# A change to a kernel

A Trainium2 kernel in raw Bass. Each change is traced through the code before it is run; then its result is given, and at the end why.

## The inputs

From the reference program:

~~~python
kernel_name = 'mk_gnn_preln_d4_gnn_r16_8eb32e'
~~~

The reference program's inputs, by name, type and shape:

~~~text
x: float32 [3125, 256]
src: int32 [103125]
dst: int32 [103125]
edge_type_64: int32 [103125]
edge_type_8: int32 [103125]
node_type_4: int32 [3125]
L0_gnn_k_linears: float32 [4, 256, 256]
L0_gnn_q_linears: float32 [4, 256, 256]
L0_gnn_v_linears: float32 [4, 256, 256]
L0_gnn_a_linears: float32 [4, 256, 256]
L0_gnn_relation_att: float32 [8, 4, 64, 64]
L0_gnn_relation_msg: float32 [8, 4, 64, 64]
L0_gnn_relation_pri: float32 [8, 4]
L0_gnn_skip: float32 [4]
L1_gnn_weight: float32 [256, 256]
L1_gnn_attn_l: float32 [4, 64]
L1_gnn_attn_r: float32 [4, 64]
L2_gnn_W_gc: float32 [256, 256]
L2_gnn_b_gc: float32 [256]
L2_gnn_W_res: float32 [256, 256]
L2_gnn_b_res: float32 [256]
L2_gnn_Wg: float32 [256, 64]
L2_gnn_bg: float32 [64]
L2_gnn_w1: float32 [64, 256, 512]
L2_gnn_b1: float32 [64, 512]
L2_gnn_w2: float32 [64, 512, 256]
L2_gnn_b2: float32 [64, 256]
L2_gnn_gamma: float32 [256]
L2_gnn_beta: float32 [256]
L3_gnn_query_emb: float32 [256]
L3_gnn_Wq: float32 [256, 256]
L3_gnn_bq: float32 [256]
L3_gnn_Wk: float32 [256, 256]
L3_gnn_bk: float32 [256]
L3_gnn_Wv: float32 [256, 256]
L3_gnn_bv: float32 [256]
L3_gnn_rel_w: float32 [64, 64]
L3_gnn_Wo: float32 [256, 256]
L3_gnn_bo: float32 [256]
L3_gnn_gamma: float32 [256]
L3_gnn_beta: float32 [256]
~~~

## The kernel

This version passes the check below. Parts that the changes do not touch are left out, as marked.

~~~python
import concourse.bass as bass
from concourse import mybir
from contextlib import ExitStack, contextmanager
F32, BF16, I32, U32 = mybir.dt.float32, mybir.dt.bfloat16, mybir.dt.int32, mybir.dt.uint32
ALU, ACT, AX = mybir.AluOpType, mybir.ActivationFunctionType, mybir.AxisListType
P = 128
N, E, D = 3125, 103125, 256
H, DK = 4, 64
NT, R8, R64 = 4, 8, 64
NB = -(-N // P)
NBP = NB + 1
NP = NBP * P
G = 4
SL = 4
EW = P * G
EP = E + EW
NI = -(-(E // EW + NB + 1) // SL) * SL
EC = 125
ER = E // EC
PAD_DST = 4000.0
BIG = float(2 ** 100)
HV = DK + 1
EX, HID, CAP = 64, 512, 1024
# ... lines 24 to 26 left out
class Stage:
    def __init__(self, nc, name):
        self.nc, self.name, self.ctx, self.sems = nc, name, ExitStack(), []
    def sb(self, name, shape, dt=F32):
        return self.ctx.enter_context(self.nc.sbuf_tensor(f"{self.name}_{name}", shape, dt))
    def ps(self, name, shape, dt=F32):
        return self.ctx.enter_context(self.nc.psum_tensor(f"{self.name}_{name}", shape, dt))
    def sem(self, name):
        s = self.nc.alloc_semaphore(f"{self.name}_{name}")
        self.sems.append(s)
        return s
    def sems_of(self, name, k):
        return [self.sem(f"{name}{i}") for i in range(k)]
# ... lines 40 to 50 left out
def rows(t, start, count=P):
    return t[bass.ds(start, count), :]
def prepare(nc, A, T, K):
    with Stage(nc, "prep") as S:
# ... lines 55 to 58 left out
        rec = S.sb("rec", [EC, ER, 4], I32)
# ... lines 60 to 69 left out
        ones = S.sb("ones", [P, 1])
# ... lines 71 to 98 left out
        stored, mask_built, sig_done = S.sem("stored"), S.sem("mask_built"), S.sem("sig_done")
        consts, cnt_built, off_ps, nit_built, ist_ps = (S.sem(x) for x in ("consts", "cnt_built", "off_ps", "nit_built", "ist_ps"))
# ... lines 101 to 185 left out
        def _(dve):
            dve.memset(zb[:, :], 0.0)
            dve.wait_ge(edges_in, 64)
            recf = rec[:, :, :].bitcast(F32)
# ... lines 190 to 206 left out
            dve.tensor_tensor(mask[:, :, 1, :], mask[:, :, 0, :], sig[:, :].unsqueeze(1).to_broadcast([P, NBP, NT]), ALU.mult).then_inc(mask_built, 1)
            dve.wait_ge(consts, 1)
            dve.wait_ge(off_ps, 1)
            dve.tensor_copy(off[:, :], pOff[0:NBP, 0:2])
            dve.tensor_copy(stepj[:, :], stepi[:, :].bitcast(I32))
# ... lines 212 to 218 stand in the diff
            dve.tensor_scalar(stepj[:, :], stepj[:, :], cb[:, 0:1], 0.0, ALU.is_lt, ALU.add, accum_out=nit[:, 0:1])
            dve.drain()
# ... lines 221 to 260 left out
            def onehots(u, c0, free, n):
                if free is not None:
                    dve.wait_ge(oh_used[u], free)
                for out, w, v in ((ohl, P, lof), (ohh, NBP, hif)):
                    last = dve.tensor_tensor(out[:, u, :, :], K["iota"][0:EC, 0:w].unsqueeze(1).to_broadcast([EC, HG, w]),
                                             v[:, bass.ds(c0, HG)].unsqueeze(2).to_broadcast([EC, HG, w]), ALU.is_equal)
                last.then_inc(oh_built[u], 1)
# ... lines 268 to 278 left out
def at_least(eng, sem, count):
    if not isinstance(count, int) or count > 0:
        eng.wait_ge(sem, count)
# ... lines 282 to 285 left out
def snap(eng, v):
    return v if isinstance(v, int) else eng.snap(v)
def normalise(nc, dve, x, stats, mv, out, var_ready, root_ready, n):
# ... lines 289 to 294 left out
    dve.tensor_scalar(out, x, mv[:, 0:1], mv[:, 2:3], ALU.subtract, ALU.mult)
    dve.drain()
# ... lines 297 to 302 stand in the diff
        ra = S.sb("ra", [DK, 2, R8, 2, DK])
        rk = S.sb("rk", [P, 2, R8, DK])
        rv = S.sb("rv", [P, 2, R8, DK])
        pri = S.sb("pri", [P, 2, R8])
# ... lines 307 to 309 left out
        mv = S.sb("mv", [P, 2, 4])
        h = S.sb("h", [P, 2, D])
# ... lines 312 to 317 stand in the diff
        pQ = S.ps("pQ", [P, 512])
        pKV = S.ps("pKV", [P, 4, P])
        pB = [S.ps(f"pB{j}", [P, R8, DK]) for j in range(4)]
        w_in, ra_in, rk_ps, rk_done = S.sem("w_in"), S.sem("ra_in"), S.sem("rk_ps"), S.sem("rk_done")
# ... lines 322 to 327 stand in the diff
        def _(sp):
            for hh in range(2):
                for j in range(2):
# ... lines 331 to 333 left out
                    with nc.allow_non_contiguous_dma(reason="8 x 4 numbers"):
                        sp.dma_start(pri[hh * DK:(hh + 1) * DK, j, :],
                                     A["L0_gnn_relation_pri"][:, 2 * j + hh].rearrange("(o r) -> o r", o=1).to_broadcast([DK, R8])).then_inc(ra_in, 16)
# ... lines 337 to 339 left out
            def step(i):
                n = snap(sp, i + 1)
                for u in range(2):
                    at_least(sp, x_used[u], i)
                    r = snap(sp, (2 * i + u) * P)
                    sp.dma_start(x[:, u, :], rows(T["x0"], r)).then_inc(x_in[u], 16)
                    sp.dma_start(mk[:, u, :], rows(T["tmask"], r)).then_inc(x_in[u], 16)
# ... lines 347 to 353 stand in the diff
            for u in range(2):
                sp.wait_ge(tab_out[u], 32 * (NBP // 2))
        @block.vector
        def _(dve):
# ... lines 358 to 364 left out
            def step(i):
                n, n32 = snap(dve, i + 1), snap(dve, (i + 1) * 32)
                for u in range(2):
                    dve.wait_ge(x_in[u], n32)
                    normalise(nc, dve, x[:, u, :], st[:, u, :], mv[:, u, :], h[:, u, :], var_ready[u], root_ready[u], n)
                    at_least(dve, t_ps[u], i)
                    for t in range(NT):
# ... lines 372 to 377 stand in the diff
            pe.wait_ge(ra_in, 16 * 12)
            for j in range(2):
                for r in range(R8):
# ... lines 381 to 408 left out
        def _(act):
            def step(i):
# ... lines 411 to 413 left out
                for u in range(2):
# ... lines 415 to 420 stand in the diff
                    for c in range(8):
                        k, hd = c // 4, c % 4
                        act.wait_ge(big_ps, snap(act, (2 * i + u) * 8 + c + 1))
                        act.activation(tab[:, u, :, k, hd * DK:(hd + 1) * DK], pB[c % 4][:, :, :], ACT.Copy).then_inc(big_out, 1)
                    act.wait_ge(big_out, snap(act, (2 * i + u) * 8 + 8))
                    act.sem_inc(tab_ready[u], 1)
            repeat(act, NBP // 2, step)
def attention_items(nc, name, table, ridx, q, agg, T, K, rel=None):
# ... lines 429 to 501 stand in the diff
                need(sp, item_done, s, k - 1)
                sp.sem_inc(turn, 1)
# ... lines 504 to 515 stand in the diff
                at_least(sp, stored[ps], before)
                sp.sem_inc(turn, 1)
                sp.dma_start(agg[bass.ds(b0, P), :], acc[:, s, :, :].rearrange("p h c -> p (h c)")).then_inc(stored[s], 16)
# ... lines 519 to 521 left out
            sp.wait_ge(stored[SL - 1], 16 * KI)
        @block.gpsimd
        def _(pool):
            pool.memset(pen[:, :, 0:1], -BIG)
# ... lines 526 to 561 stand in the diff
                    key = kv[:, s, :, 0:D].rearrange("p g (h d) -> p g h d", h=H)
# ... lines 563 to 568 stand in the diff
                need(dve, s_ps, s, k)
# ... lines 570 to 596 stand in the diff
                need(dve, part_done, s, k)
# ... lines 598 to 621 stand in the diff
        def _(pe):
# ... lines 623 to 696 stand in the diff
    with Stage(nc, "l1n") as S:
# ... lines 698 to 718 left out
        w_in, wx_ready, turn = S.sem("w_in"), S.sem("wx_ready"), S.sem("turn")
        two = lambda k: S.sems_of(k, 2)
        x_in, x_used, am_ready, t_ps, aT_ready, o_ps, x1_ready = (two(k) for k in ("x_in", "x_used", "am_ready", "t_ps", "aT_ready", "o_ps", "x1_ready"))
        var_ready, root_ready, h_ready, h_ps, hT_ready, x_ps, tb_ready, stored = (
            two(k) for k in ("var_ready", "root_ready", "h_ready", "h_ps", "hT_ready", "x_ps", "tb_ready", "stored"))
# ... lines 724 to 825 left out
def layer2_nodes(nc, A, T, K):
    WX = D + 2 * H
    with Stage(nc, "l2n") as S:
# ... lines 829 to 844 left out
        two = lambda k: S.sems_of(k, 2)
        x_in, x_used, g_in, z_ready, e_ready, var_ready, root_ready, out_ready, stored = (
            two(k) for k in ("x_in", "x_used", "g_in", "z_ready", "e_ready", "var_ready", "root_ready", "out_ready", "stored"))
        turn = S.sem("turn")
# ... lines 849 to 873 left out
            def step(i):
                n64 = snap(pool, (i + 1) * 64)
                for u in range(2):
                    pool.wait_ge(x_in[u], n64)
                    pool.sem_inc(turn, 1)
                    pool.indirect_dma_start(gd[:, u, :], None, T["table1"][:, :], bass.IndirectOffsetOnAxis(ap=di[:, u, 0:1], axis=0)).then_inc(g_in[u], 16)
                    pool.indirect_dma_start(gs[:, u, :], None, T["tablel"][:, :], bass.IndirectOffsetOnAxis(ap=si[:, u, 0:1], axis=0)).then_inc(g_in[u], 16)
# ... lines 881 to 883 left out
            def step(i):
                n = snap(act, i + 1)
                for u in range(2):
                    act.wait_ge(z_ready[u], n)
                    act.activation(al[:, u, :], z[:, u, :], ACT.Exp, accum_out=sm[:, u, 0:1]).then_inc(e_ready[u], 1)
                for u in range(2):
                    root(nc, act, mv[:, u, :], K["eps"], var_ready[u], root_ready[u], n)
# ... lines 891 to 928 left out
        rec = S.sb("rec", [P, SL, G, 4], I32)
        itf = S.sb("itf", [P, SL, 4])
        row = S.sb("row", [P, SL, G, W])
        dl = S.sb("dl", [P, SL, G])
        oh = S.sb("oh", [P, SL, G, P])
        acc = S.sb("acc", [P, SL, W])
        pA = [S.ps(f"pA{j}", [P, 512]) for j in range(2)]
        many = lambda k: S.sems_of(k, SL)
        in_ready, row_ready, dl_done, oh_ready, a_ps, item_done, stored = (
            many(k) for k in ("in_ready", "row_ready", "dl_done", "oh_ready", "a_ps", "item_done", "stored"))
        consts, turn = S.sem("consts"), S.sem("turn")
        block = S.block()
        KI = NI // SL
# ... lines 942 to 950 left out
        def prv(s, k):
            return ((s - 1) % SL, k - (s == 0))
        def need(eng, sems, s, k, per=1):
            at_least(eng, sems[s], snap(eng, (k + 1) * per))
# ... lines 955 to 983 left out
            def step(s, k, i):
                need(pool, in_ready, s, k, 32)
                pool.sem_inc(turn, 1)
                for g in range(G):
                    pool.indirect_dma_start(row[:, s, g, 0:D], None, table[:, :],
                                            bass.IndirectOffsetOnAxis(ap=rec[:, s, g, 1:2], axis=0)).then_inc(row_ready[s], 16)
# ... lines 990 to 993 left out
            def onehots(s, k):
                need(dve, in_ready, s, k, 32)
                recf = rec[:, s, :, :].bitcast(F32)
                dve.tensor_scalar(dl[:, s, :], recf[:, :, 2], itf[:, s, 0:1], None, ALU.subtract).then_inc(dl_done[s], 1)
                need(dve, dl_done, s, k)
                for g in range(G):
                    last = dve.tensor_scalar(oh[:, s, g, :], K["iota"][:, :], dl[:, s, g:g + 1], None, ALU.is_equal)
                last.then_inc(oh_ready[s], 1)
# ... lines 1002 to 1015 left out
            def step(s, k, i):
                s2, k2 = (s - 2) % SL, k - (s < 2)
                need(pe, oh_ready, s, k)
                need(pe, row_ready, s, k, 16 * G)
                need(pe, item_done, s2, k2)
                for g in range(G):
                    last = pe.matmul(pA[s % 2][:, 0:W], oh[:, s, g, :], row[:, s, g, :], start=(g == 0), stop=(g == G - 1))
                last.then_inc(a_ps[s], 1)
# ... lines 1024 to 1041 left out
        oh = S.sb("oh", [P, 2, 2, EX])
# ... lines 1043 to 1052 left out
        two = lambda k: S.sems_of(k, 2)
        w_in, turn, bias_ready = S.sem("w_in"), S.sem("turn"), S.sem("bias_ready")
        x_in, x_used, deg_ready, rt_ready, mh_ready, t_ps, mT_ready, xx_ps, xx_ready = (
            two(k) for k in ("x_in", "x_used", "deg_ready", "rt_ready", "mh_ready", "t_ps", "mT_ready", "xx_ps", "xx_ready"))
        t2_ps, xT_ready, l_ps, d_ready, e_ready, m_ready, p_ps, r_ready, stored = (
            two(k) for k in ("t2_ps", "xT_ready", "l_ps", "d_ready", "e_ready", "m_ready", "p_ps", "r_ready", "stored"))
# ... lines 1059 to 1113 left out
                        dve.tensor_scalar(oh[:, u, k, :], K["iota"][:, 0:EX], ef[:, u, k:k + 1], dv[:, u, 1:2], ALU.is_equal, ALU.mult)
# ... lines 1115 to 1201 left out
        oh = S.sb("oh", [P, NBP, EX])
# ... lines 1203 to 1208 left out
        rt_in, iotas, nt_ready, ts_ps, dg_ready, sr_ps, sl_ready, stored = (
            S.sem(k) for k in ("rt_in", "iotas", "nt_ready", "ts_ps", "dg_ready", "sr_ps", "sl_ready", "stored"))
# ... lines 1211 to 1245 left out
            dve.tensor_scalar(dg[:, :], K["ident"][0:EX, 0:EX], ts[:, 0:1], float(P), ALU.mult, ALU.mult)
# ... lines 1247 to 1256 left out
                dve.tensor_tensor(oh[:, :, :], K["iota"][:, 0:EX].unsqueeze(1).to_broadcast([P, NBP, EX]), rt[:, :, k:k + 1].to_broadcast([P, NBP, EX]), ALU.is_equal)
# ... lines 1258 to 1275 left out
def dispatch(nc, A, T, K):
    with Stage(nc, "disp") as S:
        x = S.sb("x", [P, 2, D])
        sl = S.sb("sl", [P, 2, 2], I32)
        two = lambda k: S.sems_of(k, 2)
        x_in, sent = two("x_in"), two("sent")
        turn = S.sem("turn")
# ... lines 1283 to 1285 left out
            def step(i):
                for u in range(2):
                    r = snap(sp, (2 * i + u) * P)
                    at_least(sp, sent[u], snap(sp, i * 32))
                    sp.sem_inc(turn, 1)
                    sp.dma_start(x[:, u, :], rows(T["xx"], r)).then_inc(x_in[u], 16)
                    sp.dma_start(sl[:, u, :], rows(T["slot"], r)).then_inc(x_in[u], 16)
            repeat(sp, NBP // 2, step)
        @block.gpsimd
        def _(pool):
            def step(i):
                n32 = snap(pool, (i + 1) * 32)
                for u in range(2):
                    before = snap(pool, i * 32)
# ... lines 1300 to 1314 left out
def experts(nc, A, T, K):
    with Stage(nc, "exp") as S:
# ... lines 1317 to 1329 left out
        two = lambda k: S.sems_of(k, 2)
        w_in, x_ps, xT_ready, h_ps, h_ready, y_ps, y_ready, stored = (
            two(k) for k in ("w_in", "x_ps", "xT_ready", "h_ps", "h_ready", "y_ps", "y_ready", "stored"))
        turn, zeroed, dump = S.sem("turn"), S.sem("zeroed"), S.sem("dump")
# ... lines 1334 to 1392 left out
            def step(i):
                n = snap(act, i + 1)
                for u in range(2):
                    act.wait_ge(h_ps[u], n)
                    act.activation(h1[:, u, :, :], pH[u][:, :, :], ACT.Gelu).then_inc(h_ready[u], 1)
# ... lines 1398 to 1410 left out
def combine(nc, A, T, K):
    with Stage(nc, "comb") as S:
# ... lines 1413 to 1426 left out
        pM = S.ps("pM", [P, 512])
        two = lambda k: S.sems_of(k, 2)
        x_in, y_in, used = two("x_in"), two("y_in"), two("used")
        turn, c_in, m_ps, sq_ready, v_ps, v_ready, s_ready, out_ready, stored, y_all, zr = (
            S.sem(k) for k in ("turn", "c_in", "m_ps", "sq_ready", "v_ps", "v_ready", "s_ready", "out_ready", "stored", "y_all", "zr"))
# ... lines 1432 to 1439 left out
            def step(i):
                for u in range(2):
                    r = snap(sp, (2 * i + u) * P)
                    at_least(sp, used[u], i)
                    sp.sem_inc(turn, 1)
                    sp.dma_start(x[:, u, :], rows(T["xx"], r)).then_inc(x_in[u], 16)
                    sp.dma_start(sl[:, u, :], rows(T["slot"], r)).then_inc(x_in[u], 16)
                    sp.dma_start(gt[:, u, :], rows(T["gates"], r)).then_inc(x_in[u], 16)
# ... lines 1448 to 1454 left out
            def step(i):
                n48 = snap(pool, (i + 1) * 48)
                for u in range(2):
                    pool.wait_ge(x_in[u], n48)
                    pool.sem_inc(turn, 1)
                    for k in range(2):
                        pool.indirect_dma_start(ya[:, u, k, :], None, T["yslot"][:, :], bass.IndirectOffsetOnAxis(ap=sl[:, u, k:k + 1], axis=0)).then_inc(y_in[u], 16)
# ... lines 1462 to 1464 left out
            def step(i):
                n32 = snap(dve, (i + 1) * 32)
                for u in range(2):
                    dve.wait_ge(y_in[u], n32)
                    dve.scalar_tensor_tensor(out=tmp[:, u, :], in0=ya[:, u, 0, :], scalar=gt[:, u, 0:1], in1=x[:, u, :], op0=ALU.mult, op1=ALU.add)
                    dve.drain()
                    dve.scalar_tensor_tensor(out=Y[:, bass.ds((2 * i + u) * D, D)], in0=ya[:, u, 1, :], scalar=gt[:, u, 1:2], in1=tmp[:, u, :], op0=ALU.mult, op1=ALU.add)
                    dve.drain().then_inc(used[u], 1)
# ... lines 1473 to 1501 left out
        def _(pe):
            pe.wait_ge(zr, 1)
            for go, t, done in ((y_all, Y, m_ps), (sq_ready, SQ, v_ps)):
# ... lines 1505 to 1508 left out
                pe.matmul(pM[:, 0:D], K["ones"][:, :], zero[:, :], start=False, stop=True).then_inc(done, 1)
# ... lines 1510 to 1513 left out
def layer3_nodes(nc, A, T, K):
    with Stage(nc, "l3n") as S:
        w = S.sb("w", [P, 2, 3, D])
# ... lines 1517 to 1522 stand in the diff
        h = S.sb("h", [P, 2, D])
        en = S.sb("en", [P, 2, D])
        eT = S.sb("eT", [P, 2, 2, P])
        qs = S.sb("qs", [P, 2, D])
        kv = S.sb("kv", [P, 2, 2, D])
        pE = [S.ps(f"pE{u}", [P, 4, P]) for u in range(2)]
# ... lines 1529 to 1534 stand in the diff
        block = S.block()
        @block.sync
        def _(sp):
# ... lines 1538 to 1540 left out
            sp.dma_start(qe[:, :], A["L3_gnn_query_emb"].rearrange("(o n) -> o n", o=1).to_broadcast([P, D])).then_inc(w_in, 16)
            sp.dma_start(rel[:, :], A["L3_gnn_rel_w"][:, :]).then_inc(rel_in, 16)
            def step(i):
                n = snap(sp, i + 1)
                for u in range(2):
                    r = snap(sp, (2 * i + u) * P)
                    at_least(sp, en_ready[u], i)
                    sp.sem_inc(turn, 1)
                    sp.dma_start(x[:, u, :], rows(T["x3"], r)).then_inc(x_in[u], 16)
                for u in range(2):
# ... lines 1551 to 1562 stand in the diff
        @block.vector
        def _(dve):
# ... lines 1565 to 1572 stand in the diff
                    dve.wait_ge(x_in[u], n16)
                    dve.sem_inc(turn, 1)
                    at_least(dve, stored[u], snap(dve, i * 48))
                    normalise(nc, dve, x[:, u, :], st[:, u, :], mv[:, u, :], h[:, u, :], var_ready[u], root_ready[u], n)
# ... lines 1577 to 1582 stand in the diff
            pe.wait_ge(w_in, 16 * 7)
# ... lines 1584 to 1613 left out
def output(nc, A, T, K, out):
    with Stage(nc, "fin") as S:
# ... lines 1616 to 1630 left out
        pA = [S.ps(f"pA{u}", [P, 4, P]) for u in range(2)]
        pO = [S.ps(f"pO{u}", [P, 512]) for u in range(2)]
        two = lambda k: S.sems_of(k, 2)
        w_in, turn = S.sem("w_in"), S.sem("turn")
        x_in, a_ready, a_ps, aT_ready, o_ps, var_ready, root_ready, y_ready, stored = (
# ... lines 1636 to 1712 left out
        def _(act):
            def step(i, us):
                n = snap(act, i + 1)
                for u in us:
                    act.wait_ge(a_ps[u], n)
                    act.activation(aT[:, u, :, :], pA[u][:, 0:2, :], ACT.Copy).then_inc(aT_ready[u], 1)
                for u in us:
# ... lines 1720 to 1731 stand in the diff
    with ctx:
# ... lines 1733 to 1738 stand in the diff
        layer0_nodes(nc, A, T, K)
        attention_items(nc, "l0e", T["table0"], 0, T["q0"], T["agg0"], T, K)
# ... lines 1741 to 1766 left out
~~~

## The check

Each version is built for the chip and then run in the instruction-level simulator with its race detector on. The run must end, and the outputs must be finite and agree with the reference within bounds. A version can fail by a data race, a semaphore race, a deadlock, NaN or inf, wrong values, a read of memory that it has not written, or a refusal by the build. The simulator fills memory that was never written with NaN and refuses most reads of bytes that still belong to an earlier tile.

## Change 1, to the kernel above

~~~diff
--- before.py
+++ after.py
@@ -212,7 +212,9 @@
             dve.tensor_copy(bcol[:, 1:2], bcol[:, 0:1].bitcast(I32))
             dve.tensor_copy(K["iota"][:, :], K["iota"][:, :].bitcast(I32))
             dve.tensor_copy(sel[:, 0, :], itn[:, :].bitcast(I32))
-            dve.drain()
+            dve.tensor_copy(K["identb"][:, :], K["ident"][:, :])
+            dve.drain()
+            dve.tensor_copy(K["iotab"][:, :], K["iota"][:, :])
             dve.tensor_copy(itn[:, :], sel[:, 0, :])
             dve.tensor_tensor(cb[:, :], off[:, 1:2], off[:, 0:1], ALU.subtract)
             dve.drain()
@@ -297,6 +299,14 @@
 def root(nc, act, mv, eps, var_ready, root_ready, n):
     act.wait_ge(var_ready, n)
     act.activation(mv[:, 2:3], mv[:, 1:2], ACT.Sqrt, bias=eps[:, 0:1]).then_inc(root_ready, 1)
+def split3(dve, parts, rest, x):
+    dve.tensor_copy(parts[0], x)
+    dve.drain()
+    dve.tensor_tensor(rest, x, parts[0], ALU.subtract)
+    dve.drain()
+    dve.tensor_copy(parts[1], rest)
+    dve.drain()
+    dve.tensor_tensor(parts[2], rest, parts[1], ALU.subtract)
 def layer0_nodes(nc, A, T, K):
     with Stage(nc, "l0n") as S:
         wq, wk, wv = (S.sb(f"w{c}", [P, NT, 2, D]) for c in "qkv")
@@ -312,6 +322,8 @@
         hm = S.sb("hm", [P, 2, NT, D])
         hT = S.sb("hT", [P, 2, NT * 2, P])
         qs = S.sb("qs", [P, 2, D])
+        q3 = S.sb("q3", [P, 2, 3, D], BF16)
+        qr = S.sb("qr", [P, 2, D])
         kv = S.sb("kv", [P, 2, 4, P])
         tab = S.sb("tab", [P, 2, R8, 2, D])
         pT = S.ps("pT", [P, NT * 2, P])
@@ -322,6 +334,7 @@
         x_in, x_used = S.sems_of("x_in", 2), S.sems_of("x_used", 2)
         var_ready, root_ready = S.sems_of("var_ready", 2), S.sems_of("root_ready", 2)
         hm_ready, t_ps, hT_ready, qkv_ps, kv_ready = (S.sems_of(k, 2) for k in ("hm_ready", "t_ps", "hT_ready", "qkv_ps", "kv_ready"))
+        q_split, turn = S.sems_of("q_split", 2), S.sem("turn")
         big_ps, big_out, tab_ready, tab_out = S.sem("big_ps"), S.sem("big_out"), S.sems_of("tab_ready", 2), S.sems_of("tab_out", 2)
         block = S.block()
         @block.sync
@@ -347,7 +360,9 @@
                 for u in range(2):
                     r = snap(sp, (2 * i + u) * P)
                     sp.wait_ge(tab_ready[u], n)
-                    sp.dma_start(rows(T["q0"], r), qs[:, u, :]).then_inc(tab_out[u], 16)
+                    sp.wait_ge(q_split[u], n)
+                    sp.sem_inc(turn, 1)
+                    sp.dma_start(rows(T["q0"], r), q3[:, u, :, :].rearrange("p j n -> p (j n)")).then_inc(tab_out[u], 16)
                     sp.dma_start(rows(T["table0"].rearrange("(n r) c -> n (r c)", r=R8), r),
                                  tab[:, u, :, :, :].rearrange("p r k c -> p (r k c)")).then_inc(tab_out[u], 16)
             repeat(sp, NBP // 2, step)
@@ -372,6 +387,11 @@
                         last = dve.tensor_scalar(hm[:, u, t, :], h[:, u, :], 0.0, mk[:, u, t:t + 1], ALU.max, ALU.mult)
                     last.then_inc(hm_ready[u], 1)
                     dve.drain().then_inc(x_used[u], 1)
+                for u in range(2):
+                    at_least(dve, tab_out[u], snap(dve, i * 32))
+                    dve.wait_ge(kv_ready[u], n)
+                    split3(dve, [q3[:, u, j, :] for j in range(3)], qr[:, u, :], qs[:, u, :])
+                    dve.drain().then_inc(q_split[u], 1)
             repeat(dve, NBP // 2, step)
         @block.tensor
         def _(pe):
@@ -415,6 +435,7 @@
                     act.wait_ge(t_ps[u], n)
                     act.activation(hT[:, u, :, :], pT[:, :, :], ACT.Copy).then_inc(hT_ready[u], 1)
                     at_least(act, tab_out[u], snap(act, i * 32))
+                    at_least(act, q_split[u], i)
                     act.wait_ge(qkv_ps[u], n)
                     act.activation(qs[:, u, :], pQ[:, 0:D], ACT.Copy)
                     act.activation(kv[:, u, :, :], pKV[:, :, :], ACT.Copy).then_inc(kv_ready[u], 1)
@@ -429,73 +450,77 @@
     with Stage(nc, name) as S:
         rec = S.sb("rec", [P, SL, G, 4], I32)
         itf = S.sb("itf", [P, SL, 4])
-        qb = S.sb("qb", [P, SL, D])
+        qb = S.sb("qb", [P, SL, 3, D], BF16)
         kv = S.sb("kv", [P, SL, G, 2 * D])
         dl = S.sb("dl", [P, SL, G, H])
-        oh = S.sb("oh", [P, SL, G, P])
-        ohT = S.sb("ohT", [P, SL, G, P])
+        oh = S.sb("oh", [P, SL, G, P], BF16)
+        ohf = S.sb("ohf", [P, SL, G, P])
+        ohT = S.sb("ohT", [P, SL, G, P], BF16)
         dT = S.sb("dT", [G * H, SL, P])
         pen = S.sb("pen", [G * H, SL, P + 1])
         prod = S.sb("prod", [P, G, D])
         sc = S.sb("sc", [P, SL, G, H])
         run = S.sb("run", [G * H, P])
-        fl = S.sb("fl", [G * H, SL, 2, P])
-        flT = S.sb("flT", [P, 2, G, H])
-        crow = S.sb("crow", [1, G, 2, H])
+        fl = S.sb("fl", [G * H, SL, 2, P], BF16)
+        flT = S.sb("flT", [P, 2, G, H], BF16)
+        crow = S.sb("crow", [1, G, 2, H], BF16)
+        oneb = S.sb("oneb", [1, P], BF16)
         miss = S.sb("miss", [P, G, H])
         cand = S.sb("cand", [P, SL, H, G + 1])
         mx = S.sb("mx", [P, SL, H])
+        mxb = S.sb("mxb", [P, H], BF16)
         df = S.sb("df", [P, H])
         fac = S.sb("fac", [P, SL, H])
         z = S.sb("z", [P, G, H])
         vw = S.sb("vw", [P, SL, G, H, HV])
         part = S.sb("part", [P, H, HV])
         acc = S.sb("acc", [P, SL, H, HV])
-        pOT = S.ps("pOT", [P, G, P])
+        pOT = S.ps("pOT", [P, 2 * G, P], BF16)
         pQE = [S.ps(f"pQE{j}", [P, G, D]) for j in range(2)]
         pC = S.ps("pC", [P, 512])
         pS = pC[0:G * H, 0:P]
-        pFL = pC[:, 256:256 + 2 * G * H].rearrange("p (k g h) -> p k g h", k=2, g=G)
+        pFL = pC[:, 256:256 + G * H].bitcast(BF16).rearrange("p (k g h) -> p k g h", k=2, g=G)
         pM = pC[:, 320:320 + 2 * G * H].rearrange("p (g k h) -> p g k h", k=2, g=G)
         pSh = pC[:, 384:384 + G * H].rearrange("p (g h) -> p g h", g=G)
         pA = S.ps("pA", [P, 512])
-        pD = pA[0:G * H, 384:384 + P]
+        pD = S.ps("pD", [P, 512])
         many = lambda k: S.sems_of(k, SL)
         in_ready, kv_ready, oh_ready, oh_ps, ohT_ready, qe_ps = (many(k) for k in ("in_ready", "kv_ready", "oh_ready", "oh_ps", "ohT_ready", "qe_ps"))
         dl_done, prod_done, sc_ready, s_ps, run_done, fl_ready, fl_ps, flT_ready = (
             many(k) for k in ("dl_done", "prod_done", "sc_ready", "s_ps", "run_done", "fl_ready", "fl_ps", "flT_ready"))
-        pen_done, last_done, m_ps, miss_done, cand_done, mx_ready, sh_ps, df_ready, fac_ready, z_ready, w_ready, vw_ready, a_ps, part_done = (
-            many(k) for k in ("pen_done", "last_done", "m_ps", "miss_done", "cand_done", "mx_ready", "sh_ps", "df_ready", "fac_ready", "z_ready", "w_ready",
-                              "vw_ready", "a_ps", "part_done"))
+        pen_done, last_done, m_ps, miss_done, cand_done, mx_done, mx_ready, sh_ps, df_ready, fac_ready, z_ready, w_ready, vw_ready, vwa_ready, a_ps, part_done = (
+            many(k) for k in ("pen_done", "last_done", "m_ps", "miss_done", "cand_done", "mx_done", "mx_ready", "sh_ps", "df_ready", "fac_ready", "z_ready", "w_ready",
+                              "vw_ready", "vwa_ready", "a_ps", "part_done"))
         item_done, stored, consts, turn = many("item_done"), many("stored"), S.sem("consts"), S.sem("turn")
+        AW = 2 if rel is None else 3
         if rel is not None:
             key_done = many("key_done")
-            relw = S.sb("relw", [R64, DK])
-            ohr = S.sb("ohr", [P, SL, G, R64])
-            ohrT = S.sb("ohrT", [R64, SL, G, P])
-            pRT = S.ps("pRT", [P, G, P])
-            pR = pRT[:, 0:2, :].rearrange("p a (b d) -> p (a b) d", d=DK)
+            relw = S.sb("relw", [R64, 3, DK], BF16)
+            ohr = S.sb("ohr", [P, SL, G, R64], BF16)
+            ohrT = S.sb("ohrT", [R64, SL, G, P], BF16)
+            pR = pD[:, 256:512].rearrange("p (g d) -> p g d", g=G)
         block = S.block()
         KI = NI // SL
-        def over_items(eng, step, first=0):
+        LEAD = 2
+        def over_items(eng, step):
             for s in range(SL):
-                step(s, 0, s, False)
+                step(s, 0, s, SL)
             with eng.Fori(1, KI - 1) as k:
                 kk = snap(eng, k + 0)
                 for s in range(SL):
-                    step(s, kk, k * SL + s, False)
+                    step(s, kk, k * SL + s, SL)
             for s in range(SL):
-                step(s, KI - 1, (KI - 1) * SL + s, s == SL - 1)
-        def nxt(s, k):
-            return ((s + 1) % SL, k + (s + 1) // SL)
-        def prv(s, k):
-            return ((s - 1) % SL, k - (s == 0))
+                step(s, KI - 1, (KI - 1) * SL + s, SL - 1 - s)
+        def later(s, k, d=1):
+            return ((s + d) % SL, k + (s + d) // SL)
         def need(eng, sems, s, k, per=1):
             at_least(eng, sems[s], snap(eng, (k + 1) * per))
+        def is_before_first(k):
+            return isinstance(k, int) and k < 0
         @block.sync
         def _(sp):
             if rel is not None:
-                sp.dma_start(relw[:, :], rel[:, :]).then_inc(consts, 16)
+                sp.dma_start(relw[:, :, :].rearrange("p j d -> p (j d)"), rel[:, :]).then_inc(consts, 16)
             def load(s, k, i):
                 e0 = sp.value_load(K["items"][0:1, 0, bass.ds(i, 1)], min_val=0, max_val=E)
                 b0 = sp.value_load(K["items"][0:1, 1, bass.ds(i, 1)], min_val=0, max_val=NB * P)
@@ -504,12 +529,12 @@
                 sp.dma_start(rec[:, s, :, :].rearrange("p g c -> p (g c)"),
                              T["rec"][bass.ds(e0, EW), :].rearrange("(p g) c -> p (g c)", g=G)).then_inc(in_ready[s], 16)
                 sp.dma_start(itf[:, s, :], T["itemf"][bass.ds(i, 1), :].to_broadcast([P, 4])).then_inc(in_ready[s], 16)
-                sp.dma_start(qb[:, s, :], q[bass.ds(b0, P), :]).then_inc(in_ready[s], 16)
+                sp.dma_start(qb[:, s, :, :].rearrange("p j n -> p (j n)"), q[bass.ds(b0, P), :]).then_inc(in_ready[s], 16)
             for s in range(SL):
                 load(s, 0, s)
-            def step(s, k, i, last):
+            def step(s, k, i, left):
                 b0 = sp.value_load(K["items"][0:1, 1, bass.ds(i, 1)], min_val=0, max_val=NB * P)
-                ps, pk = prv(s, k)
+                ps, pk = later(s, k, -1)
                 mine, before = snap(sp, k + 1), snap(sp, (pk + 1) * 16)
                 at_least(sp, item_done[s], mine)
                 sp.sem_inc(turn, 1)
@@ -526,36 +551,36 @@
             pool.memset(pen[:, :, P:P + 1], -BIG)
             pool.memset(crow[:, :, 0, :], 0.0)
             pool.memset(crow[:, :, 1, :], -1.0)
+            pool.memset(oneb[:, :], 1.0)
             pool.memset(acc[:, SL - 1, :, :], 0.0)
             pool.memset(mx[:, SL - 1, :], 0.0)
             pool.drain().then_inc(consts, 16)
-            def step(s, k, i, last):
+            def step(s, k, i, left):
                 need(pool, in_ready, s, k, 48)
                 pool.sem_inc(turn, 1)
                 for g in range(G):
                     pool.indirect_dma_start(kv[:, s, g, :], None, table[:, :],
                                             bass.IndirectOffsetOnAxis(ap=rec[:, s, g, ridx:ridx + 1], axis=0)).then_inc(kv_ready[s], 16)
+                recf = rec[:, s, :, :].bitcast(F32)
+                pool.tensor_scalar(dl[:, s, :, :], recf[:, :, 2:3].to_broadcast([P, G, H]), itf[:, s, 0:1], None, ALU.subtract).then_inc(dl_done[s], 1)
+                need(pool, dl_done, s, k)
+                pool.sem_inc(turn, 1)
+                for g in range(G):
+                    last = pool.tensor_scalar(oh[:, s, g, :], K["iotab"][:, :], dl[:, s, g, 0:1], None, ALU.is_equal)
+                if rel is not None:
+                    for g in range(G):
+                        last = pool.tensor_scalar(ohr[:, s, g, :], K["iotab"][:, 0:R64], recf[:, g, 3:4], None, ALU.is_equal)
+                last.then_inc(oh_ready[s], 1)
             over_items(pool, step)
         @block.vector
         def _(dve):
             dve.wait_ge(consts, 16 + 16 * (rel is not None))
-            def onehots(s, k):
-                need(dve, in_ready, s, k, 48)
-                recf = rec[:, s, :, :].bitcast(F32)
-                dve.tensor_scalar(dl[:, s, :, :], recf[:, :, 2:3].to_broadcast([P, G, H]), itf[:, s, 0:1], None, ALU.subtract).then_inc(dl_done[s], 1)
-                need(dve, dl_done, s, k)
-                for g in range(G):
-                    last = dve.tensor_scalar(oh[:, s, g, :], K["iota"][:, :], dl[:, s, g, 0:1], None, ALU.is_equal)
-                if rel is not None:
-                    for g in range(G):
-                        last = dve.tensor_scalar(ohr[:, s, g, :], K["iota"][:, 0:R64], recf[:, g, 3:4], None, ALU.is_equal)
-                last.then_inc(oh_ready[s], 1)
             def segments(s, k):
                 need(dve, ohT_ready, s, k)
                 dve.tensor_tensor(pen[:, s, 1:P], dT[:, s, 0:P - 1], dT[:, s, 1:P], ALU.subtract).then_inc(pen_done[s], 1)
                 need(dve, pen_done, s, k)
                 dve.tensor_scalar(fl[:, s, 1, :], pen[:, s, 1:P + 1], 0.0, None, ALU.is_lt).then_inc(last_done[s], 1)
-            def scores(s, k):
+            def products(s, k):
                 need(dve, kv_ready, s, k, 16 * G)
                 need(dve, qe_ps, s, k)
                 if rel is not None:
@@ -563,6 +588,7 @@
                     dve.tensor_tensor(key, key, pR.unsqueeze(2).to_broadcast([P, G, H, DK]), ALU.add).then_inc(key_done[s], 1)
                     need(dve, key_done, s, k)
                 dve.tensor_tensor(prod[:, :, :], pQE[s % 2][:, :, :], kv[:, s, :, 0:D], ALU.mult).then_inc(prod_done[s], 1)
+            def scores(s, k):
                 need(dve, prod_done, s, k)
                 dve.tensor_reduce(sc[:, s, :, :], prod[:, :, :].rearrange("p g (h d) -> p g h d", h=H), AX.X, ALU.add).then_inc(sc_ready[s], 1)
             def run_max(s, k):
@@ -570,27 +596,28 @@
                 need(dve, last_done, s, k)
                 dve.tensor_tensor_scan(run[:, :], pen[:, s, 0:P], pS, 0.0, ALU.add, ALU.max).then_inc(run_done[s], 1)
                 need(dve, run_done, s, k)
-                dve.tensor_tensor(fl[:, s, 0, :], run[:, :], fl[:, s, 1, :], ALU.mult).then_inc(fl_ready[s], 1)
+                dve.scalar_tensor_tensor(out=fl[:, s, 0, :], in0=pen[:, s, 1:P + 1], scalar=0.0, in1=run[:, :], op0=ALU.is_lt, op1=ALU.mult).then_inc(fl_ready[s], 1)
             def node_max(s, k):
-                ps, pk = prv(s, k)
+                ps, pk = later(s, k, -1)
                 dve.tensor_scalar(cand[:, s, :, G], mx[:, ps, :], itf[:, s, 1:2], itf[:, s, 2:3], ALU.mult, ALU.add)
                 need(dve, m_ps, s, k)
                 dve.tensor_scalar(miss[:, :, :], pM[:, :, 1, :], BIG, None, ALU.mult).then_inc(miss_done[s], 1)
                 need(dve, miss_done, s, k)
                 dve.tensor_tensor(cand[:, s, :, 0:G].rearrange("p h g -> p g h"), pM[:, :, 0, :], miss[:, :, :], ALU.add).then_inc(cand_done[s], 1)
                 need(dve, cand_done, s, k)
-                dve.tensor_reduce(mx[:, s, :], cand[:, s, :, :], AX.X, ALU.max).then_inc(mx_ready[s], 1)
-                need(dve, mx_ready, s, k)
+                dve.tensor_reduce(mxb[:, :], cand[:, s, :, :], AX.X, ALU.max).then_inc(mx_ready[s], 1)
+                dve.tensor_reduce(mx[:, s, :], cand[:, s, :, :], AX.X, ALU.max).then_inc(mx_done[s], 1)
+                need(dve, mx_done, s, k)
                 dve.tensor_tensor(df[:, :], cand[:, s, :, G], mx[:, s, :], ALU.subtract).then_inc(df_ready[s], 1)
             def shifted(s, k):
                 need(dve, sh_ps, s, k)
                 dve.tensor_tensor(z[:, :, :], sc[:, s, :, :], pSh, ALU.subtract).then_inc(z_ready[s], 1)
             def weigh(s, k):
                 need(dve, w_ready, s, k)
-                dve.tensor_tensor(vw[:, s, :, :, 0:DK], kv[:, s, :, D:2 * D].rearrange("p g (h d) -> p g h d", h=H),
-                                  vw[:, s, :, :, DK:HV].to_broadcast([P, G, H, DK]), ALU.mult).then_inc(vw_ready[s], 1)
+                dve.tensor_tensor(vw[:, s, AW:G, :, 0:DK], kv[:, s, AW:G, D:2 * D].rearrange("p g (h d) -> p g h d", h=H),
+                                  vw[:, s, AW:G, :, DK:HV].to_broadcast([P, G - AW, H, DK]), ALU.mult).then_inc(vw_ready[s], 1)
             def merge(s, k):
-                ps, pk = prv(s, k)
+                ps, pk = later(s, k, -1)
                 need(dve, fac_ready, s, k)
                 need(dve, item_done, ps, pk)
                 dve.tensor_tensor(part[:, :, :], acc[:, ps, :, :], fac[:, s, :].unsqueeze(2).to_broadcast([P, H, HV]), ALU.mult).then_inc(part_done[s], 1)
@@ -598,24 +625,23 @@
                 need(dve, a_ps, s, k)
                 need(dve, stored, s, k - 1, 16)
                 dve.tensor_tensor(acc[:, s, :, :], part[:, :, :], pA[:, 0:H * HV].rearrange("p (h c) -> p h c", h=H), ALU.add).then_inc(item_done[s], 1)
-            onehots(0, 0)
+            products(0, 0)
+            scores(0, 0)
             segments(0, 0)
-            scores(0, 0)
-            def step(s, k, i, last):
-                ns, nk = nxt(s, k)
-                ps, pk = prv(s, k)
-                if not (isinstance(pk, int) and pk < 0):
-                    merge(ps, pk)
+            def step(s, k, i, left):
                 run_max(s, k)
-                if not last:
-                    onehots(ns, nk)
+                if left:
+                    products(*later(s, k))
                 node_max(s, k)
-                if not last:
-                    segments(ns, nk)
+                if left:
+                    segments(*later(s, k))
                 shifted(s, k)
+                before = later(s, k, -1)
+                if not is_before_first(before[1]):
+                    merge(*before)
+                if left:
+                    scores(*later(s, k))
                 weigh(s, k)
-                if not last:
-                    scores(ns, nk)
             over_items(dve, step)
             merge(SL - 1, KI - 1)
         @block.tensor
@@ -623,74 +649,99 @@
             pe.wait_ge(consts, 16 + 16 * (rel is not None))
             def turn_onehots(s, k):
                 need(pe, oh_ready, s, k)
-                pe.transpose(pD, dl[:, s, :, :].rearrange("p g h -> p (g h)"), K["ident"][:, :])
+                pe.transpose(pD[0:G * H, 0:P], dl[:, s, :, :].rearrange("p g h -> p (g h)"), K["ident"][:, :])
                 if rel is not None:
                     for g in range(G):
-                        pe.transpose(pRT[0:R64, g, :], ohr[:, s, g, :], K["ident"][:, :])
+                        pe.transpose(pOT[0:R64, G + g, :], ohr[:, s, g, :], K["identb"][:, :])
                 for g in range(G):
-                    last = pe.transpose(pOT[:, g, :], oh[:, s, g, :], K["ident"][:, :])
+                    last = pe.transpose(pOT[:, g, :], oh[:, s, g, :], K["identb"][:, :])
                 last.then_inc(oh_ps[s], 1)
-            def queries(s, k, g0, g1):
+            def queries(s, k):
                 need(pe, ohT_ready, s, k)
-                if rel is not None and g0 == 0:
+                if rel is not None:
                     for g in range(G):
-                        pe.matmul(pR[:, g, :], ohrT[:, s, g, :], relw[:, :], start=True, stop=True)
-                for g in range(g0, g1):
-                    last = pe.matmul(pQE[s % 2][:, g, :], ohT[:, s, g, :], qb[:, s, :], start=True, stop=True)
-                if g1 == G:
-                    last.then_inc(qe_ps[s], 1)
-            turn_onehots(0, 0)
-            queries(0, 0, 0, G)
-            def step(s, k, i, last):
-                ns, nk = nxt(s, k)
+                        for j in range(3):
+                            pe.matmul(pR[:, g, :], ohrT[:, s, g, :], relw[:, j, :], start=(j == 0), stop=(j == 2))
+                for g in range(G):
+                    for j in range(3):
+                        last = pe.matmul(pQE[s % 2][:, g, :], ohT[:, s, g, :], qb[:, s, j, :], start=(j == 0), stop=(j == 2))
+                last.then_inc(qe_ps[s], 1)
+            def turn_scores(s, k):
                 need(pe, sc_ready, s, k)
                 pe.transpose(pS, sc[:, s, :, :].rearrange("p g h -> p (g h)"), K["ident"][:, :]).then_inc(s_ps[s], 1)
+            def sums(s, k, g0, g1):
+                need(pe, vw_ready, s, k)
+                need(pe, vwa_ready, s, k)
+                ps, pk = later(s, k, -1)
+                need(pe, item_done, ps, pk)
+                for g in range(g0, g1):
+                    last = pe.matmul(pA[:, 0:H * HV], ohf[:, s, g, :], vw[:, s, g, :, :].rearrange("p h c -> p (h c)"), start=(g == 0), stop=(g == G - 1))
+                if g1 == G:
+                    last.then_inc(a_ps[s], 1)
+            for d in range(LEAD):
+                if rel is not None and d > 0:
+                    need(pe, key_done, d - 1, 0)
+                turn_onehots(d, 0)
+                queries(d, 0)
+            turn_scores(0, 0)
+            def step(s, k, i, left):
+                before = later(s, k, -1)
+                first = is_before_first(before[1])
                 need(pe, fl_ready, s, k)
                 pe.sem_inc(turn, 1)
                 for j in range(2):
-                    lastm = pe.transpose(pFL[:, j, :, :].rearrange("p g h -> p (g h)"), fl[:, s, j, :], K["ident"][0:G * H, 0:G * H])
-                lastm.then_inc(fl_ps[s], 1)
-                if not last:
-                    turn_onehots(ns, nk)
+                    last = pe.transpose(pFL[:, j, :, :].rearrange("p g h -> p (g h)"), fl[:, s, j, :], K["identb"][0:G * H, 0:G * H])
+                last.then_inc(fl_ps[s], 1)
+                if left >= LEAD and rel is None:
+                    turn_onehots(*later(s, k, LEAD))
+                if not first:
+                    sums(*before, 0, 1)
                 need(pe, flT_ready, s, k)
-                pe.matmul(pM.rearrange("p g k h -> p (g k h)"), K["ones"][0:1, :], crow[:, :, :, :].rearrange("p g k h -> p (g k h)"), start=True, stop=False)
+                pe.matmul(pM.rearrange("p g k h -> p (g k h)"), oneb[:, :], crow[:, :, :, :].rearrange("p g k h -> p (g k h)"), start=True, stop=False)
                 for g in range(G):
-                    lastm = pe.matmul(pM[:, g, :, :], oh[:, s, g, :], flT[:, :, g, :], start=False, stop=(g == G - 1))
-                lastm.then_inc(m_ps[s], 1)
-                if not last:
-                    queries(ns, nk, 0, 2)
+                    last = pe.matmul(pM[:, g, :, :], oh[:, s, g, :], flT[:, :, g, :], start=False, stop=(g == G - 1))
+                last.then_inc(m_ps[s], 1)
+                if not first:
+                    sums(*before, 1, G)
                 need(pe, mx_ready, s, k)
                 for g in range(G):
-                    lastm = pe.matmul(pSh[:, g, :], ohT[:, s, g, :], mx[:, s, :], start=True, stop=True)
-                lastm.then_inc(sh_ps[s], 1)
-                if not last:
-                    queries(ns, nk, 2, G)
-                need(pe, vw_ready, s, k)
-                ps, pk = prv(s, k)
-                need(pe, item_done, ps, pk)
-                for g in range(G):
-                    lastm = pe.matmul(pA[:, 0:H * HV], oh[:, s, g, :], vw[:, s, g, :, :].rearrange("p h c -> p (h c)"), start=(g == 0), stop=(g == G - 1))
-                lastm.then_inc(a_ps[s], 1)
+                    last = pe.matmul(pSh[:, g, :], ohT[:, s, g, :], mxb[:, :], start=True, stop=True)
+                last.then_inc(sh_ps[s], 1)
+                if left >= LEAD:
+                    if rel is not None:
+                        turn_onehots(*later(s, k, LEAD))
+                    queries(*later(s, k, LEAD))
+                if left:
+                    turn_scores(*later(s, k))
             over_items(pe, step)
+            sums(SL - 1, KI - 1, 0, G)
         @block.scalar
         def _(act):
             def turned(s, k):
                 need(act, oh_ps, s, k)
                 if rel is not None:
-                    act.activation(ohrT[:, s, :, :], pRT[0:R64, :, :], ACT.Copy)
-                act.activation(dT[:, s, :], pD, ACT.Copy, scale=BIG)
-                act.activation(ohT[:, s, :, :], pOT[:, :, :], ACT.Copy).then_inc(ohT_ready[s], 1)
-            turned(0, 0)
-            def step(s, k, i, last):
-                ns, nk = nxt(s, k)
+                    act.activation(ohrT[:, s, :, :], pOT[0:R64, G:2 * G, :], ACT.Copy)
+                act.activation(dT[:, s, :], pD[0:G * H, 0:P], ACT.Copy, scale=BIG)
+                act.activation(ohT[:, s, :, :], pOT[:, 0:G, :], ACT.Copy).then_inc(ohT_ready[s], 1)
+            for d in range(LEAD):
+                turned(d, 0)
+            def step(s, k, i, left):
                 need(act, fl_ps, s, k)
                 act.activation(flT[:, :, :, :], pFL, ACT.Copy).then_inc(flT_ready[s], 1)
-                if not last:
-                    turned(ns, nk)
+                if left >= LEAD and rel is None:
+                    turned(*later(s, k, LEAD))
+                act.activation(ohf[:, s, :, :], oh[:, s, :, :], ACT.Copy)
                 need(act, df_ready, s, k)
                 act.activation(fac[:, s, :], df[:, :], ACT.Exp).then_inc(fac_ready[s], 1)
+                if left >= LEAD and rel is not None:
+                    turned(*later(s, k, LEAD))
                 need(act, z_ready, s, k)
                 act.activation(vw[:, s, :, :, DK:HV].rearrange("p g h o -> p g (h o)"), z[:, :, :], ACT.Exp).then_inc(w_ready[s], 1)
+                need(act, w_ready, s, k)
+                for g in range(AW):
+                    for h in range(H):
+                        last = act.activation(vw[:, s, g, h, 0:DK], kv[:, s, g, D + h * DK:D + (h + 1) * DK], ACT.Copy, scale=vw[:, s, g, h, DK:HV])
+                last.then_inc(vwa_ready[s], 1)
             over_items(act, step)
 def layer1_nodes(nc, A, T, K):
     WX = D + 2 * H
@@ -1517,6 +1568,10 @@
         b = S.sb("b", [1, 3, D])
         qe = S.sb("qe", [P, D])
         rel = S.sb("rel", [R64, DK])
+        relr = S.sb("relr", [R64, DK])
+        rel3 = S.sb("rel3", [R64, 3, DK], BF16)
+        q3 = S.sb("q3", [P, 2, 3, D], BF16)
+        qr = S.sb("qr", [P, 2, D])
         x = S.sb("x", [P, 2, D])
         st = S.sb("st", [P, 2, 6])
         mv = S.sb("mv", [P, 2, 4])
@@ -1529,6 +1584,7 @@
         pQ = [S.ps(f"pQ{u}", [P, 512]) for u in range(2)]
         pK = [S.ps(f"pK{u}", [P, 512]) for u in range(2)]
         two = lambda k: S.sems_of(k, 2)
+        q_split = two("q_split")
         w_in, rel_in, rel_ready, rel_out, turn = (S.sem(k) for k in ("w_in", "rel_in", "rel_ready", "rel_out", "turn"))
         x_in, var_ready, root_ready, h_done, en_ready, e_ps, eT_ready, q_ps, kv_ready, stored = (
             two(k) for k in ("x_in", "var_ready", "root_ready", "h_done", "en_ready", "e_ps", "eT_ready", "q_ps", "kv_ready", "stored"))
@@ -1551,12 +1607,14 @@
                     r = snap(sp, (2 * i + u) * P)
                     sp.wait_ge(kv_ready[u], n)
                     sp.sem_inc(turn, 1)
-                    sp.dma_start(rows(T["q3"], r), qs[:, u, :]).then_inc(stored[u], 16)
+                    sp.wait_ge(q_split[u], n)
+                    sp.sem_inc(turn, 1)
+                    sp.dma_start(rows(T["q3"], r), q3[:, u, :, :].rearrange("p j n -> p (j n)")).then_inc(stored[u], 16)
                     sp.dma_start(rows(T["table3"], r), kv[:, u, :, :].rearrange("p k n -> p (k n)")).then_inc(stored[u], 16)
                     sp.dma_start(rows(T["h3"], r), h[:, u, :]).then_inc(stored[u], 16)
             repeat(sp, NBP // 2, step)
             sp.wait_ge(rel_ready, 1)
-            sp.dma_start(T["rel"][:, :], rel[:, :]).then_inc(rel_out, 16)
+            sp.dma_start(T["rel"][:, :], rel3[:, :, :].rearrange("p j d -> p (j d)")).then_inc(rel_out, 16)
             sp.wait_ge(rel_out, 16)
             for u in range(2):
                 sp.wait_ge(stored[u], 48 * (NBP // 2))
@@ -1565,8 +1623,10 @@
             dve.wait_ge(w_in, 16 * 7)
             dve.tensor_scalar(qe[:, :], qe[:, :], 0.1, None, ALU.mult)
             dve.wait_ge(rel_in, 16)
-            dve.tensor_scalar(rel[:, :], rel[:, :], 0.2, None, ALU.mult).then_inc(rel_ready, 1)
-            dve.drain()
+            dve.tensor_scalar(rel[:, :], rel[:, :], 0.2, None, ALU.mult)
+            dve.drain()
+            split3(dve, [rel3[:, j, :] for j in range(3)], relr[:, :], rel[:, :])
+            dve.drain().then_inc(rel_ready, 1)
             def step(i):
                 n, n16 = snap(dve, i + 1), snap(dve, (i + 1) * 16)
                 for u in range(2):
@@ -1577,6 +1637,10 @@
                     dve.tensor_scalar(h[:, u, :], h[:, u, :], 0.0, None, ALU.max)
                     dve.drain()
                     dve.tensor_tensor(en[:, u, :], h[:, u, :], qe[:, :], ALU.add).then_inc(en_ready[u], 1)
+                for u in range(2):
+                    dve.wait_ge(kv_ready[u], n)
+                    split3(dve, [q3[:, u, j, :] for j in range(3)], qr[:, u, :], qs[:, u, :])
+                    dve.drain().then_inc(q_split[u], 1)
             repeat(dve, NBP // 2, step)
         @block.tensor
         def _(pe):
@@ -1720,12 +1784,12 @@
                     root(nc, act, mv[:, u, :], K["eps"], var_ready[u], root_ready[u], n)
             over_blocks(act, step)
 SCRATCH = {"x0": ([NP, D], F32), "rec": ([EP, 4], I32), "tmask": ([NP, 2 * NT], F32), "itemf": ([NI, 4], F32), "rdego": ([NP, 1], F32),
-           "q0": ([NP, D], F32), "table0": ([NP * R8, 2 * D], F32), "agg0": ([NP, H * HV], F32),
+           "q0": ([NP, 3 * D], BF16), "table0": ([NP * R8, 2 * D], F32), "agg0": ([NP, H * HV], F32),
            "x1": ([NP, D], F32), "table1": ([NP, D + 2 * H], F32), "tablel": ([NP, H], F32),
            "x2": ([NP, D], F32), "h2": ([NP, D], F32), "table2": ([NP, D], F32), "agg2": ([NP, D + 1], F32),
            "xx": ([NP, D], F32), "route": ([NP, 8], F32), "slot": ([NP, 2], I32), "gates": ([NP, 2], F32),
            "xslot": ([SLOTS + P, D], F32), "yslot": ([SLOTS + P, D], F32), "x3": ([NP, D], F32), "h3": ([NP, D], F32),
-           "q3": ([NP, D], F32), "table3": ([NP, 2 * D], F32), "rel": ([R64, DK], F32), "agg3": ([NP, H * HV], F32)}
+           "q3": ([NP, 3 * D], BF16), "table3": ([NP, 2 * D], F32), "rel": ([R64, 3 * DK], BF16), "agg3": ([NP, H * HV], F32)}
 DEBUG = False
 def build(nc, A, out):
     ctx = ExitStack()
@@ -1733,6 +1797,7 @@
         T = {k: nc.dram_tensor(f"t_{k}", s, d, **({"kind": "ExternalOutput"} if DEBUG else {})).ap() for k, (s, d) in SCRATCH.items()}
         sb = lambda name, shape, dt=F32: ctx.enter_context(nc.sbuf_tensor(f"k_{name}", shape, dt))
         K = {"ident": sb("ident", [P, P]), "ones": sb("ones", [P, P]), "upper": sb("upper", [P, P]), "iota": sb("iota", [P, P]),
+             "iotab": sb("iotab", [P, P], BF16), "identb": sb("identb", [P, P], BF16),
              "eps": sb("eps", [P, 1]), "items": sb("items", [1, 2, NI], I32),
              "count": sb("count", [EX, 1]), "tiles": sb("tiles", [1, NTILE], I32)}
         prepare(nc, A, T, K)
~~~

### Trace

1. Hunks in order.
 - prep: adds copies into `K["identb"]` and `K["iotab"]` around a drain.
 - `split3`: a new helper, three bf16 parts with drains.
 - layer 0: `q3`, `qr`, `q_split`; the q0 store reads `q3`; DVE gets a second loop; ACT gets a `q_split` wait.
 - attention, buffers: bf16 tiles, `ohf`, `oneb`, `mxb`; `pOT` becomes bf16 with 2G blocks, `pFL` is bitcast, `pD` gets its own tile, `pRT` goes and `pR` moves into `pD`.
 - attention, engines: one-hots go to Pool; DVE, PE and ACT are reordered with `LEAD = 2`; value weighing is split between ACT and DVE.
 - layer 3: `q3`, `rel3`, `q_split`. SCRATCH: q0, q3, rel become bf16, three parts wide. K gains two constants.

2. prep. `iotab` copies `iota` after the drain that follows the in-place int-to-float copy, so it reads floats. `identb` reads `K["ident"]` after `wait_ge(consts, 1)`. The builder of `ident` is left out, so whether that count covers it is not printed. A later drain follows both copies, and the readers are in later stages.

3. Layer 0, `q3` and `qs`. Can ACT overwrite `qs` before it is split? At i=1, ACT waits `q_split[u]` >= 1, which DVE's drain raises after the last read. Can DVE overwrite `q3` under the store? It waits `tab_out[u]` >= 32, the full count of both DMAs of trip 0. Trip 0 skips both waits. Closed.

4. Layer 0, deadlock? DVE step i ends by waiting `kv_ready[0..1]` at i+1. ACT needs `t_ps`, `qkv_ps` and older `tab_out`; PE needs `hm_ready`, raised for both u before DVE's new loop. SP's store at i waits for `q_split` i+1, and SP has already issued trip i's x loads. Trip 12, the last of 13, is alike. No cycle.

5. Layer 3. `q3` is rewritten after DVE's `at_least(dve, stored[u], i*48)` earlier in the same step. `qs` for trip i+1 comes from matmuls on `en` of trip i+1, which DVE produces after trip i's drain. The ACT text is left out, but that dependence is enough. `rel3` is drained before `rel_ready`. The shapes 3*256 and 3*64 match SCRATCH.

6. PSUM count in attention: `pOT` is 8*128*2 = 2048 bytes, one bank; the two `pQE` take two banks each; `pC`, `pA` and `pD` one each. Total 8, with or without `rel`. `pFL` is 16 fp32 words bitcast to 32 bf16, equal to 2*4*4; each transpose writes 16 adjacent elements, an even run on a 4-byte boundary, as the Trainium skill's PSUM page asks. SBUF sums to roughly 95 KB, far from the limit.

7. Operand types. `oh`, `ohT`, `ohrT`, `fl`, `flT`, `crow`, `oneb`, `mxb`, `qb` and `relw` are bf16 on both sides of each matmul; `ohf` with `vw` and `dl` with `ident` are fp32. bf16 transposes write bf16. Pool touches only SBUF. `oneb`, `crow` and `pen` are written by Pool before the drain that feeds `consts`. One question stays: `dve.tensor_reduce(mxb[:, :], ..., ALU.max)` writes bf16. A maximum accumulates no sum and its inputs are bf16-exact (step 12), but the builder's rule for such an output is not printed.

8. Bank `pC`. PE writes `pFL` after `fl_ready`, past DVE's read of `pS`. It writes `pM` after `flT_ready`, past ACT's read. It writes `pSh` after `mx_ready`; the `pM` reads finished at `cand_done`. It writes the next `pS` after `sc_ready` of s+1, which DVE raises after `shifted(s)`; but does that prove `pSh` was read? `scores(s+1)` follows `z` on the same in-order engine, and its increment comes later in the queue; moreover `merge` of the previous item with its waits stands between them for all but item 0. Closed. The three-part groups and `pA` group also finish without another start in their bank: between `sums(...,0,1)` and `sums(...,1,G)` PE writes only `pM`, in `pC`.

9. Banks `pOT`, `pD`, `pQE`. `turn_onehots(s+2)` follows `queries(s+1)`, which waited `ohT_ready(s+1)`, ACT's last read. With `rel`, it also must follow DVE's read of `pR` for s+1: PE has waited `mx_ready(s)`, and DVE runs `products(s+1)`, waiting `key_done`, before `node_max(s)`. In the prologue the line `need(pe, key_done, d - 1, 0)` covers d=1. `queries(s+2)` reuses `pQE[s % 2]`; `products(s)` was in the earlier step and `prod_done` was awaited. No collision.

10. Single buffers after the move of `merge`. Formerly `merge(ps)` stood first, waiting `fac_ready` before `node_max` wrote `df` again. Now `df(s)` is written before `merge(s-1)`. Is ACT's read of `df(s-1)` over? DVE waits `m_ps(s)`; PE's `pM` waits `flT_ready(s)`, which ACT raises after `fac(s-1)` and after the exp reading `z(s-1)`. The Trainium skill's PSUM page calls ACT a strict FIFO. So `df` and `z` are safe. `mxb(s)` is written after `sh_ps(s-1)` was awaited; `prod` after `s_ps(s)`, hence after `scores(s)`; `flT(s)` follows `fl_ps(s)`, later than `pM(s-1)` on PE.

11. Slots and Pool. Pool rewrites `dl`, `oh`, `ohr`, `kv` of slot s after `in_ready` at 48*(k+1); that load follows `item_done(s, k-1)`, hence `a_ps`, hence `vw_ready` and `vwa_ready`, after ACT's copy into `ohf` and all `kv` reads. Pool waits `dl_done` before using `dl`, as cross-core order demands. ACT reads `oh` after `fl_ps`, itself after `oh_ps(s)`. ACT and DVE write disjoint `vw` halves, and PE waits for both.

12. Values. `fl` rounds the run maximum to bf16, so `pM`, `cand`, `mx` and `mxb` all hold the same bf16-exact number, and 2^100 is exact in bf16. The softmax shift is then consistent. Indices below 128 are exact; three bf16 parts keep the fp32 query.

13. Order and ends. Item 0: DVE `products(0)`, `scores(0)`; PE has turned items 0 and 1; `later(0,0,-1)` gives k=-1, so merge and sums skip. Middle, k=5, s=2: PE needs `oh_ready` of slot 0, k=6, whose load follows `item_done` of slot 0, k=5, merged by DVE one step earlier. `scores(s+1)` needs `merge(s-1)`, needing `a_ps(s-1)`, issued by PE before `turn_scores`. With `rel`, ACT turns s+2 before `z_ready(s)`, and DVE's `shifted` needs only `sh_ps`, already issued. Last group: `left` 3,2,1,0, so s=0,1 turn items 2,3; `sums` and `merge` close the final item. No cycle. SP's lines after the store are left out; they must not use `last` or `nxt`, which cannot be read here.

14. Forecast: a pass. The riskiest moved access is the `df` write ahead of `merge`, closed by `need(pe, flT_ready, s, k)`. What remains is a builder refusal of the bf16 reduce, then the unseen order of `ident`.

Verdict before the run: it passes the check (chance of passing: 75 in 100).

### Result

The version passed the check.

## Why change 1 passed

A near version failed with a data race:

~~~text
PsumBankConflict: PSUM bank conflict (core 0): PE WRITE(l3e_pD) and the earlier DVE READ(l3e_pD) both use PSUM bank 7, partitions 0-31, and nothing orders them: the earlier instruction is DVE instruction #7307 and engine PE is only synchronized with DVE instructions through #7306.
Prior Instruction I-7704 : DVE TensorTensor wait:S[l3e_qe_ps0]>=1 out=[dt.float32@l3e_kv_set:[[8192, 128], [512, 4], [1, 256]]] in=[dt.float32@l3e_kv_set:[[8192, 128], [512, 4], [1, 256]], dt.float32@l3e_pD_set+256:[[512, 128], [64, 4], [0, 4], [1, 64]]] op=AluOpType.add  update:S[l3e_key_done0]++1
[cut]
~~~

From that version to this one:

~~~diff
--- before.py
+++ after.py
@@ -680,4 +680,6 @@
                     last.then_inc(a_ps[s], 1)
             for d in range(LEAD):
+                if rel is not None and d > 0:
+                    need(pe, key_done, d - 1, 0)
                 turn_onehots(d, 0)
                 queries(d, 0)
~~~

The change moves `pR` into `pD[:, 256:512]`, the same PSUM bank as the `dl` transpose target `pD[0:G * H, 0:P]`. The PSUM page's rule decides it: two engines must be kept apart by bank and 32-partition quadrant, not by address, so disjoint columns do not help.

The weak place is the prologue. With `LEAD = 2`, PE turns items 0 and 1 before the main loop. For item 1, `turn_onehots(1, 0)` writes `pD` while DVE may still be adding `pR` of item 0 into `key`. `queries(0, 0)` only waits for `ohT_ready`, which is ACT's read.

The lines `if rel is not None and d > 0:` and `need(pe, key_done, d - 1, 0)` make PE wait for that add. The near version lacks just these two lines. Its message names PE's write of `l3e_pD` against DVE's TensorTensor reading `l3e_pD_set+256`, which waits `l3e_qe_ps0` and raises `l3e_key_done0`: item 0's key addition. PE was synchronized one DVE instruction short of it.

In the loop, `turn_onehots(*later(s, k, LEAD))` with `rel` follows `need(pe, mx_ready, s, k)`, and DVE runs `products` of the next item, with its `key_done` wait, before `node_max`.

On a chip. No chip run of this version is shown, and a pass in the simulator leaves that open.

The trace in hindsight. The forecast was right. Step 9 decided it: it names the `pR` read, the loop's protection by `mx_ready`, and the prologue line that the near version lacks.

Step 10's order is true: after the `fac` and `z` exps of `s-1`, ACT waits at `need(act, w_ready, s, k)` before it reaches `flT(s)`. A second proof is that `sums(*before, 0, 1)` waits `vwa_ready` of the previous item before PE issues `pM(s)`.

Step 11 gives a wrong reason for Pool's `dl_done` wait. `dl` and the one-hots made from it start at the same partition, so each Q7 core reads only partitions that it wrote itself, and cross-core order does not demand that wait.

The pass settles step 7's doubt about the bf16 reduce and step 2's about `ident`, as far as the check goes. Steps 2, 5 and 13 leaned on left-out lines.

To carry over. When a buffer that one engine reads is moved into a PSUM bank that another engine writes at other columns, check the reader's completion before every such write, prologue iterations included, by bank and quadrant.
